# A change to a kernel

A Trainium2 kernel in raw Bass. Each change is traced through the code before it is run; then its result is given, and at the end why.

## The inputs

From the reference program:

~~~python
kernel_name = 'mk_dlrm_tower_d1_rec_r8_d3adf9'
~~~

The reference program's inputs, by name, type and shape:

~~~text
dense_ctx: float32 [1024, 16]
ids: int32 [1024, 39]
tbl_0: float32 [12500, 16]
tbl_1: float32 [125000, 16]
tbl_2: float32 [1250, 16]
tbl_3: float32 [1000, 16]
tbl_4: float32 [1250, 16]
tbl_5: float32 [1250, 16]
tbl_6: float32 [1000, 16]
tbl_7: float32 [1000, 16]
tbl_8: float32 [125000, 16]
tbl_9: float32 [12500, 16]
tbl_10: float32 [1250, 16]
tbl_11: float32 [1250, 16]
tbl_12: float32 [1000, 16]
tbl_13: float32 [12500, 16]
tbl_14: float32 [125000, 16]
tbl_15: float32 [125000, 16]
tbl_16: float32 [12500, 16]
tbl_17: float32 [125000, 16]
tbl_18: float32 [12500, 16]
tbl_19: float32 [1250, 16]
tbl_20: float32 [1250, 16]
tbl_21: float32 [1250, 16]
tbl_22: float32 [1000, 16]
tbl_23: float32 [12500, 16]
tbl_24: float32 [1000, 16]
tbl_25: float32 [125000, 16]
tbl_26: float32 [1250, 16]
tbl_27: float32 [1250, 16]
tbl_28: float32 [12500, 16]
tbl_29: float32 [12500, 16]
tbl_30: float32 [125000, 16]
tbl_31: float32 [1250, 16]
tbl_32: float32 [125000, 16]
tbl_33: float32 [12500, 16]
tbl_34: float32 [125000, 16]
tbl_35: float32 [12500, 16]
tbl_36: float32 [1000, 16]
tbl_37: float32 [125000, 16]
tbl_38: float32 [12500, 16]
W_top1: float32 [272, 512]
b_top1: float32 [512]
W_top2: float32 [512, 256]
b_top2: float32 [256]
W_top3: float32 [256, 1]
L0_rec_W0: float32 [1521, 128]
L0_rec_W1: float32 [4992, 128]
~~~

## The kernel

This version passes the check below.

~~~python
from contextlib import ExitStack
import numpy as np
import concourse.bass as bass
import concourse.mybir as mybir
FIELDS, DIM, BATCH, OUT = 39, 16, 1024, 128
TILE = 128
TILES, PAIRS = BATCH // TILE, BATCH // TILE // 2
CHUNKS = 4
COLS = TILE * DIM // CHUNKS
OFFSETS = list(range(1, 20)) + [0]
SLOTS = [3] * 6 + [2]
STEPS = len(SLOTS)
ROWS = [s * FIELDS for s in SLOTS]
STACK = 3 * FIELDS
GROUP = 128 // DIM
GROUPS = 4
PART = 32
EXT = FIELDS + 1
PAIR = 2 * TILE
CTX, H1, H2 = 16, 512, 256
Z_RING = 4
SUM_AT = [(n // 24, n // 6 % 4, n % 6) for n in range(6, 30)]
TOP_AT = [(1, 1, 2), (1, 1, 4), (1, 2, 2), (1, 2, 4), (1, 3, 2), (1, 3, 3), (1, 3, 4)]
SPLIT_AT = [(2, 2), (2, 4), (2, 6), (3, 0)]
def build(nc, dense_t, ids, tables, w0_mn, w0_nm, w1, wt1, bt1, wt2, bt2, wt3,
          pick, ident, mask, out):
    f32, f32r, bf16, i32 = mybir.dt.float32, mybir.dt.float32r, mybir.dt.bfloat16, mybir.dt.int32
    ALU, ACT = mybir.AluOpType, mybir.ActivationFunctionType
    with ExitStack() as ctx:
        def sbuf(name, shape, dt=f32):
            return ctx.enter_context(nc.sbuf_tensor(name, shape, dt))
        def sem(name):
            return ctx.enter_context(nc.semaphore(name))
        w0_sb = sbuf("w0_sb", [STACK, STEPS, OUT])
        w0_other = sbuf("w0_other", [STACK, STEPS, OUT])
        w0_hi = sbuf("w0_hi", [STACK, STEPS, OUT], f32r)
        w0_lo = sbuf("w0_lo", [STACK, STEPS, OUT], f32r)
        w1_sb = sbuf("w1_sb", [OUT, FIELDS, OUT])
        wt1_sb = sbuf("wt1_sb", [128, 2, H1])
        wt1_ctx = sbuf("wt1_ctx", [CTX, H1])
        wt2_sb = sbuf("wt2_sb", [128, H1 // 128, H2])
        wt3_sb = sbuf("wt3_sb", [128, H2 // 128])
        bt1_sb = sbuf("bt1_sb", [128, H1 // 128])
        bt2_sb = sbuf("bt2_sb", [128, H2 // 128])
        pick_in_sb = sbuf("pick_in_sb", [STACK, len(OFFSETS) * FIELDS + STACK])
        pick_all = sbuf("pick_all", [STACK, len(OFFSETS) * FIELDS + STACK], bf16)
        pick_sb = pick_all[:, 0:len(OFFSETS) * FIELDS]
        copies_sb = pick_all[:, len(OFFSETS) * FIELDS:]
        ident_sb = sbuf("ident_sb", [128, 128])
        ident_bf = sbuf("ident_bf", [128, 128], bf16)
        mask_sb = sbuf("mask_sb", [128, GROUP])
        ids_sb = sbuf("ids_sb", [TILE, TILES, FIELDS], i32)
        ids_now = sbuf("ids_now", [TILE, 2, FIELDS], i32)
        rows_sb = sbuf("rows_sb", [TILE, 2, FIELDS * DIM])
        parts_sb = sbuf("parts_sb", [TILE, DIM, STACK], bf16)
        rest_sb = sbuf("rest_sb", [TILE, DIM, FIELDS])
        gate_sb = sbuf("gate_sb", [1, 2])
        xt_sb = sbuf("xt_sb", [STACK, 2, TILE, DIM], bf16)
        a_sb = sbuf("a_sb", [STACK, 2, COLS])
        z_sb = sbuf("z_sb", [STACK, Z_RING, COLS])
        z_hi = sbuf("z_hi", [STACK, Z_RING, COLS], f32r)
        z_lo = sbuf("z_lo", [STACK, Z_RING, COLS], f32r)
        x1t_sb = sbuf("x1t_sb", [OUT, COLS])
        x1g_sb = sbuf("x1g_sb", [128, GROUPS, OUT])
        xd_sb = sbuf("xd_sb", [128, 2, GROUPS, GROUP, EXT])
        g_sb = sbuf("g_sb", [OUT, 2, EXT, PAIR])
        z2_sb = sbuf("z2_sb", [OUT, PAIR])
        ctx_sb = sbuf("ctx_sb", [CTX, PAIR])
        h1_sb = sbuf("h1_sb", [128, H1 // 128, PAIR])
        h2_sb = sbuf("h2_sb", [128, H2 // 128, PAIR])
        y_sb = sbuf("y_sb", [1, PAIRS, PAIR])
        ring = [ctx.enter_context(nc.psum_tensor(f"ring{k}", [128, COLS], f32)) for k in range(3)]
        acc = [ctx.enter_context(nc.psum_tensor(f"acc{k}", [128, COLS], f32)) for k in range(2)]
        turn = ctx.enter_context(nc.psum_tensor("turn", [128, COLS], f32))
        g_ps = ctx.enter_context(nc.psum_tensor("g_ps", [128, COLS], f32))
        top_ps = ctx.enter_context(nc.psum_tensor("top_ps", [128, COLS], f32))
        turn_bf = turn[:, :].bitcast(bf16)
        ids_in = sem("ids_in")
        pick_in = sem("pick_in")
        pick_ready = sem("pick_ready")
        w0_in = sem("w0_in")
        mask_in = sem("mask_in")
        top_in = sem("top_in")
        bias_in = sem("bias_in")
        ctx_in = sem("ctx_in")
        ident_bf_ready = sem("ident_bf_ready")
        w0_folded = sem("w0_folded")
        mask_set = sem("mask_set")
        ids_copied = sem("ids_copied")
        gate_passed = sem("gate_passed")
        gathered = [sem("gathered_even"), sem("gathered_odd")]
        split_step = sem("split_step")
        xt_turned = sem("xt_turned")
        xt_ready = sem("xt_ready")
        a_picked = sem("a_picked")
        a_ready = sem("a_ready")
        b_picked = sem("b_picked")
        z_ready = sem("z_ready")
        zh_ready = sem("zh_ready")
        zl_ready = sem("zl_ready")
        w0_done = sem("w0_done")
        x1t_ready = sem("x1t_ready")
        x1_turned = sem("x1_turned")
        x1g_ready = sem("x1g_ready")
        xg_picked = sem("xg_picked")
        xd_ready = sem("xd_ready")
        g_done = sem("g_done")
        g_ready = sem("g_ready")
        top_done = sem("top_done")
        top_ready = sem("top_ready")
        stored = sem("stored")
        def wait(engine, semaphore, value):
            if isinstance(value, int) and value <= 0:
                return
            engine.wait_ge(semaphore, value)
        def by_pairs(engine, pair):
            pair(0, True, False)
            with engine.Fori(1, PAIRS - 1) as i:
                pair(i, False, False)
            pair(PAIRS - 1, False, True)
        block = ctx.enter_context(nc.Block())
        @block.sync
        def _(sp):
            full = STEPS - 1
            sp.dma_start(ids_sb[:, :, :], ids.rearrange("(t p) f -> p t f", p=TILE)).then_inc(ids_in, 16)
            sp.dma_start(ident_sb[:, :], ident).then_inc(mask_in, 16)
            sp.dma_start(mask_sb[:, :], mask).then_inc(mask_in, 16)
            sp.dma_start(pick_in_sb[:, :], pick).then_inc(pick_in, 16)
            for weights, dst in ((w0_mn, w0_sb), (w0_nm, w0_other)):
                sp.dma_start(dst[:, 0:full, :],
                             weights[0:full * STACK, :].rearrange("(t p) o -> p t o", p=STACK)).then_inc(w0_in, 16)
                left = weights.shape[0] - full * STACK
                sp.dma_start(dst[0:left, full, :], weights[full * STACK:, :]).then_inc(w0_in, 16)
            sp.dma_start(w1_sb[:, :, :], w1.rearrange("(m n) o -> n m o", n=OUT)).then_inc(top_in, 16)
            sp.dma_start(wt1_sb[:, :, :], wt1[0:2 * OUT, :].rearrange("(c p) h -> p c h", p=128)).then_inc(top_in, 16)
            sp.dma_start(wt1_ctx[:, :], wt1[2 * OUT:, :]).then_inc(top_in, 16)
            sp.dma_start(wt2_sb[:, :, :], wt2.rearrange("(c p) h -> p c h", p=128)).then_inc(top_in, 16)
            sp.dma_start(wt3_sb[:, :], wt3).then_inc(top_in, 16)
            sp.dma_start(bt1_sb[:, :], bt1).then_inc(bias_in, 16)
            sp.dma_start(bt2_sb[:, :], bt2).then_inc(bias_in, 16)
            def pair(j):
                wait(sp, top_done, 8 * j - 3)
                sp.dma_start(ctx_sb[:, :], dense_t[:, bass.ds(j * PAIR, PAIR)]).then_inc(ctx_in, 16)
            pair(0)
            with sp.Fori(1, PAIRS) as j:
                pair(j)
            sp.wait_ge(top_ready, 8 * PAIRS + 1)
            sp.dma_start(out, y_sb[:, :, :].rearrange("p j b -> p (j b)")).then_inc(stored, 16)
            sp.wait_ge(stored, 16)
        @block.gpsimd
        def _(pool):
            nc.gpsimd.memset(gate_sb[:, :], 0.0).then_inc(gate_passed, 1)
            pool.wait_ge(ids_in, 16)
            def pair(i, first, last):
                for u in range(2):
                    t = 2 * i + u
                    wait(pool, gathered[u], 16 * FIELDS * i)
                    nc.gpsimd.tensor_copy(ids_now[:, u, :], ids_sb[:, bass.ds(t, 1), :].rearrange(
                        "p t f -> p (t f)")).then_inc(ids_copied, 1)
                    pool.wait_ge(gate_passed, t + 1)
                    wait(pool, split_step, 4 * (t - 2) + 2)
                    pool.wait_ge(ids_copied, t + 1)
                    nc.gpsimd.tensor_tensor(gate_sb[:, 1:2], gate_sb[:, 0:1], gate_sb[:, 0:1],
                                            ALU.add).then_inc(gate_passed, 1)
                    for f in range(FIELDS):
                        nc.gpsimd.indirect_dma_start(
                            rows_sb[:, u, f * DIM:(f + 1) * DIM], None, tables[f],
                            bass.IndirectOffsetOnAxis(ap=ids_now[:, u, f:f + 1], axis=0)).then_inc(gathered[u], 16)
            by_pairs(pool, pair)
        @block.vector
        def _(dve):
            full = STEPS - 1
            dve.wait_ge(w0_in, 64)
            nc.vector.tensor_tensor(w0_sb[:, 0:full, :], w0_sb[:, 0:full, :], w0_other[:, 0:full, :],
                                    ALU.add).then_inc(w0_folded, 1)
            nc.vector.tensor_tensor(w0_sb[0:FIELDS, full, :], w0_sb[0:FIELDS, full, :],
                                    w0_other[0:FIELDS, full, :], ALU.add).then_inc(w0_folded, 1)
            dve.wait_ge(w0_folded, 2)
            nc.vector.tensor_copy(w0_hi[:, 0:full, :], w0_sb[:, 0:full, :]).then_inc(w0_folded, 1)
            nc.vector.tensor_copy(w0_hi[0:ROWS[full], full, :], w0_sb[0:ROWS[full], full, :]).then_inc(w0_folded, 1)
            dve.wait_ge(w0_folded, 4)
            nc.vector.tensor_tensor(w0_lo[:, 0:full, :], w0_sb[:, 0:full, :], w0_hi[:, 0:full, :].bitcast(f32),
                                    ALU.subtract).then_inc(w0_folded, 1)
            nc.vector.tensor_tensor(w0_lo[0:ROWS[full], full, :], w0_sb[0:ROWS[full], full, :],
                                    w0_hi[0:ROWS[full], full, :].bitcast(f32), ALU.subtract).then_inc(w0_folded, 1)
            dve.wait_ge(mask_in, 32)
            nc.vector.tensor_copy(ident_bf[:, :], ident_sb[:, :]).then_inc(ident_bf_ready, 1)
            dve.wait_ge(pick_in, 16)
            nc.vector.tensor_copy(pick_all[:, :], pick_in_sb[:, :]).then_inc(pick_ready, 1)
            for half in range(2):
                for g in range(GROUPS):
                    nc.vector.tensor_copy(xd_sb[:, half, g, :, FIELDS], mask_sb[:, :]).then_inc(mask_set, 1)
            def split(t, u, step):
                rows = rows_sb[:, u, :].rearrange("p (m d) -> p d m", d=DIM)
                part = [parts_sb[:, :, k * FIELDS:(k + 1) * FIELDS] for k in range(3)]
                if step == 0:
                    dve.wait_ge(gathered[u], 8 * FIELDS * (t - u + 2))
                    wait(dve, xt_turned, 2 * t)
                    nc.vector.tensor_copy(part[0], rows).then_inc(split_step, 1)
                    return
                dve.wait_ge(split_step, 4 * t + step)
                if step == 1:
                    nc.vector.tensor_tensor(rest_sb[:, :, :], rows, part[0], ALU.subtract).then_inc(split_step, 1)
                elif step == 2:
                    nc.vector.tensor_copy(part[1], rest_sb[:, :, :]).then_inc(split_step, 1)
                else:
                    nc.vector.tensor_tensor(part[2], rest_sb[:, :, :], part[1], ALU.subtract).then_inc(split_step, 1)
            def product(c, q, s):
                rows, slot = ROWS[s], (q * STEPS + s) % Z_RING
                if s == 0:
                    dve.wait_ge(a_ready, c + 1)
                dve.wait_ge(b_picked, STEPS * c + s + 1)
                wait(dve, zl_ready, STEPS * c + s - Z_RING + 1)
                where = ring[(0, 1, 2, 0, 1, 0, 1)[s]]
                nc.vector.tensor_tensor(z_sb[0:rows, slot, :], where[0:rows, :], a_sb[0:rows, q % 2, :],
                                        ALU.mult).then_inc(z_ready, 1)
            def rest(c, q, s):
                rows, slot = ROWS[s], (q * STEPS + s) % Z_RING
                dve.wait_ge(zh_ready, STEPS * c + s + 1)
                wait(dve, w0_done, STEPS * c + s - Z_RING + 1)
                nc.vector.tensor_tensor(z_lo[0:rows, slot, :], z_sb[0:rows, slot, :],
                                        z_hi[0:rows, slot, :].bitcast(f32), ALU.subtract).then_inc(zl_ready, 1)
            def diagonal(c, q, half):
                if half == 0:
                    dve.wait_ge(xg_picked, c + 1)
                    wait(dve, g_done, GROUPS * (c - 1))
                g0, shape = 2 * half, [128, 2, GROUP, FIELDS]
                x = ring[2][:, g0 * FIELDS:(g0 + 2) * FIELDS].rearrange("p (g m) -> p g m", g=2)
                nc.vector.tensor_tensor(
                    xd_sb[:, q % 2, g0:g0 + 2, :, 0:FIELDS], x.unsqueeze(2).to_broadcast(shape),
                    mask_sb[:, :].unsqueeze(1).unsqueeze(3).to_broadcast(shape), ALU.mult).then_inc(xd_ready, 1)
            def chunk(t, u, q, first_tile, last_tile, carried):
                c = CHUNKS * t + q
                for s in range(STEPS):
                    product(c, q, s)
                    if s >= 2:
                        rest(c, q, s - 2)
                    elif carried:
                        rest(c - 1, (q - 1) % CHUNKS, s + 5)
                    if q < 3 and s == 6:
                        diagonal(c, q, 0)
                    if s == 0 and q > 0:
                        diagonal(c - 1, q - 1, 1)
                    if q == 3 and s in (3, 4):
                        diagonal(c, q, s - 3)
                    if (q, s) in SPLIT_AT and not (first_tile or last_tile):
                        split(t + 1, 1 - u, SPLIT_AT.index((q, s)))
            def pair(i, first, last):
                for u in range(2):
                    for q in range(CHUNKS):
                        chunk(2 * i + u, u, q, first and u == 0, last and u == 1, not (first and q == 0))
                    if first and u == 0:
                        for s in (5, 6):
                            rest(3, 3, s)
                        for step in range(4):
                            split(1, 1, step)
            for step in range(4):
                split(0, 0, step)
            by_pairs(dve, pair)
            for s in (5, 6):
                rest(CHUNKS * TILES - 1, 3, s)
        @block.scalar
        def _(act):
            act.wait_ge(bias_in, 32)
            nc.scalar.copy(y_sb[:, 0, 0:1], bt1_sb[0:1, 0:1]).then_inc(top_ready, 1)
            def keep_xt(t, u, half):
                act.wait_ge(xt_turned, 2 * t + half + 1)
                if half == 0:
                    wait(act, xg_picked, CHUNKS * (t - 1))
                nc.scalar.copy(xt_sb[:, u, :, 8 * half:8 * half + 8],
                               turn_bf[0:STACK, :].rearrange("k (d b) -> k b d", d=8)).then_inc(xt_ready, 1)
            def keep_a(c, q):
                act.wait_ge(a_picked, c + 1)
                wait(act, z_ready, STEPS * (c - 1))
                nc.scalar.copy(a_sb[:, q % 2, :], ring[2][0:STACK, :]).then_inc(a_ready, 1)
            def keep_zh(c, q, s):
                rows, slot = ROWS[s], (q * STEPS + s) % Z_RING
                act.wait_ge(z_ready, STEPS * c + s + 1)
                wait(act, w0_done, STEPS * c + s - Z_RING + 1)
                nc.scalar.copy(z_hi[0:rows, slot, :], z_sb[0:rows, slot, :]).then_inc(zh_ready, 1)
            def keep_x1t(c, q):
                act.wait_ge(w0_done, STEPS * (c + 1))
                wait(act, x1_turned, c)
                nc.scalar.copy(x1t_sb[:, :], acc[q % 2][:, :]).then_inc(x1t_ready, 1)
            def keep_x1g(c):
                act.wait_ge(x1_turned, c + 1)
                wait(act, g_done, GROUPS * c)
                nc.scalar.copy(x1g_sb[:, :, :], turn[:, :].rearrange("p (g n) -> p g n", g=GROUPS)
                               ).then_inc(x1g_ready, 1)
            def keep_g(i, u, q, g):
                act.wait_ge(g_done, GROUPS * (CHUNKS * (2 * i + u) + q) + g + 1)
                b0 = u * TILE + (q * GROUPS + g) * GROUP
                nc.scalar.copy(g_sb[:, bass.ds(i % 2, 1), :, b0:b0 + GROUP].rearrange("n s m b -> n (s b) m"),
                               g_ps[:, 0:GROUP * EXT].rearrange("n (b m) -> n b m", m=EXT)).then_inc(g_ready, 1)
            def keep_top(j, k):
                act.wait_ge(top_done, 8 * j + k + 1)
                if k == 0:
                    nc.scalar.copy(z2_sb[:, :], top_ps[:, 0:PAIR]).then_inc(top_ready, 1)
                elif k < 5:
                    nc.scalar.activation(h1_sb[:, k - 1, :], top_ps[:, 0:PAIR], ACT.Relu,
                                         bias=bt1_sb[:, k - 1:k]).then_inc(top_ready, 1)
                elif k < 7:
                    nc.scalar.activation(h2_sb[:, k - 5, :], top_ps[:, 0:PAIR], ACT.Relu,
                                         bias=bt2_sb[:, k - 5:k - 4]).then_inc(top_ready, 1)
                else:
                    nc.scalar.copy(y_sb[:, bass.ds(j, 1), :].rearrange("p j b -> p (j b)"),
                                   top_ps[0:1, 0:PAIR]).then_inc(top_ready, 1)
            def place(i, u, q, back):
                n = CHUNKS * u + q - back
                return (i if n >= 0 else i - 1), n // CHUNKS % 2, n % CHUNKS
            def chunk(i, u, q, first, last):
                t = 2 * i + u
                c = CHUNKS * t + q
                first_tile, last_tile = first and u == 0, last and u == 1
                turns_xt = q == 3 and not (first_tile or last_tile)
                has_before = not (first_tile and q == 0)
                carried = not (first and q == 0)
                tower = {s: TOP_AT.index((u, q, s)) + 1 for s in range(STEPS) if (u, q, s) in TOP_AT and not first}
                keep_zh(c, q, 0)
                if carried and not (first_tile and q == 1):
                    keep_g(*place(i, u, q, 2), 3)
                keep_zh(c, q, 1)
                if carried:
                    keep_x1t(c - 1, (q - 1) % CHUNKS)
                keep_zh(c, q, 2)
                if has_before:
                    keep_x1g(c - 1)
                if (u, q) == (1, 1) and not first:
                    keep_top(i - 1, 0)
                keep_zh(c, q, 3)
                if turns_xt:
                    keep_xt(t + 1, 1 - u, 0)
                if q < 3:
                    keep_a(c + 1, q + 1)
                keep_zh(c, q, 4)
                if has_before:
                    keep_g(*place(i, u, q, 1), 0)
                if turns_xt:
                    keep_xt(t + 1, 1 - u, 1)
                if 2 in tower:
                    keep_top(i - 1, tower[2])
                keep_zh(c, q, 5)
                if has_before:
                    keep_g(*place(i, u, q, 1), 1)
                if 3 in tower:
                    keep_top(i - 1, tower[3])
                keep_zh(c, q, 6)
                if turns_xt:
                    keep_a(c + 1, 0)
                if has_before:
                    keep_g(*place(i, u, q, 1), 2)
                if 4 in tower:
                    keep_top(i - 1, tower[4])
            def finish_chunk(i, u, q):
                c = CHUNKS * (2 * i + u) + q
                keep_g(*place(i, u, q, 1), 3)
                keep_x1t(c, q)
            def pair(i, first, last):
                for u in range(2):
                    for q in range(CHUNKS):
                        chunk(i, u, q, first, last)
                    if first and u == 0:
                        finish_chunk(0, 0, 3)
                        keep_xt(1, 1, 0)
                        keep_xt(1, 1, 1)
                        keep_a(CHUNKS, 0)
            keep_xt(0, 0, 0)
            keep_xt(0, 0, 1)
            keep_a(0, 0)
            by_pairs(act, pair)
            finish_chunk(PAIRS - 1, 1, 3)
            keep_x1g(CHUNKS * TILES - 1)
            for g in range(GROUPS):
                keep_g(PAIRS - 1, 1, 3, g)
            for k in range(8):
                keep_top(PAIRS - 1, k)
        @block.tensor
        def _(pe):
            def turn_xt(t, half):
                if half == 0:
                    pe.wait_ge(split_step, 4 * t + 4)
                    wait(pe, x1g_ready, 4 * t - 1)
                else:
                    pe.wait_ge(xt_ready, 2 * t + 1)
                for d in range(8):
                    last = nc.tensor.transpose(turn_bf[0:STACK, d * TILE:(d + 1) * TILE],
                                               parts_sb[:, 8 * half + d, :], ident_bf[:, :])
                last.then_inc(xt_turned, 1)
            def chunk_of_x(u, q):
                return xt_sb[:, u, PART * q:PART * (q + 1), :].rearrange("k b d -> k (b d)")
            def pick_a(u, q):
                nc.tensor.matmul(ring[2][0:STACK, :], copies_sb, chunk_of_x(u, q),
                                 start=True, stop=True).then_inc(a_picked, 1)
            def pick_b(u, q, s):
                k0 = sum(ROWS[:s])
                nc.tensor.matmul(ring[(0, 1, 2, 0, 1, 0, 1)[s]][0:ROWS[s], :], pick_sb[:, k0:k0 + ROWS[s]],
                                 chunk_of_x(u, q), start=True, stop=True).then_inc(b_picked, 1)
            def weigh(c, q, s):
                pe.wait_ge(zl_ready, STEPS * c + s + 1)
                if s == 0:
                    wait(pe, x1t_ready, c - 1)
                rows, slot = ROWS[s], (q * STEPS + s) % Z_RING
                terms = [(w0_lo, z_hi), (w0_hi, z_hi), (w0_hi, z_lo)]
                for n, (w, z) in enumerate(terms):
                    last = nc.tensor.matmul(acc[q % 2][:, :], w[0:rows, s, :], z[0:rows, slot, :],
                                            start=(s == 0 and n == 0), stop=(s == STEPS - 1 and n == 2))
                last.then_inc(w0_done, 1)
            def pick_x(u, q):
                for g in range(GROUPS):
                    b0 = (q * GROUPS + g) * GROUP
                    last = nc.tensor.matmul(ring[2][:, g * FIELDS:(g + 1) * FIELDS],
                                            xt_sb[:, u, b0:b0 + GROUP, :].rearrange("k b d -> k (b d)"),
                                            pick_sb[:, (len(OFFSETS) - 1) * FIELDS:], start=True, stop=True)
                last.then_inc(xg_picked, 1)
            def turn_x1(c, q, xt_halves):
                pe.wait_ge(x1t_ready, c + 1)
                if q == 3:
                    wait(pe, xt_ready, xt_halves)
                else:
                    wait(pe, x1g_ready, c)
                for g in range(GROUPS):
                    last = nc.tensor.transpose(turn[:, g * OUT:(g + 1) * OUT],
                                               x1t_sb[:, g * 128:(g + 1) * 128], ident_sb[:, :])
                last.then_inc(x1_turned, 1)
            def g_group(c, q, g):
                if g == 0:
                    pe.wait_ge(x1g_ready, c + 1)
                if g % 2 == 0:
                    pe.wait_ge(xd_ready, 2 * c + g // 2 + 1)
                wait(pe, g_ready, GROUPS * c + g)
                nc.tensor.matmul(g_ps[:, 0:GROUP * EXT], x1g_sb[:, g, :],
                                 xd_sb[:, q % 2, g, :, :].rearrange("p b m -> p (b m)"),
                                 start=True, stop=True).then_inc(g_done, 1)
            def sum_x2(j, m0, m1):
                if m0 == 0:
                    pe.wait_ge(top_ready, 8 * j + 1)
                    pe.wait_ge(g_ready, 8 * GROUPS * (j + 1))
                for m in range(m0, m1):
                    last = nc.tensor.matmul(top_ps[:, 0:PAIR], w1_sb[:, m, :], g_of(j, m),
                                            start=(m == 0), stop=(m == FIELDS - 1))
                if m1 == FIELDS:
                    last.then_inc(top_done, 1)
            def g_of(j, m):
                return g_sb[:, bass.ds(j % 2, 1), m, :].rearrange("n s b -> n (s b)")
            def top(j, k):
                pe.wait_ge(top_ready, 8 * j + k + 1)
                dst = top_ps[:, 0:PAIR]
                if k < 5:
                    if k == 1:
                        pe.wait_ge(ctx_in, 16 * (j + 1))
                    h = slice((k - 1) * 128, k * 128)
                    terms = [(wt1_sb[:, 0, h], g_of(j, FIELDS)), (wt1_sb[:, 1, h], z2_sb[:, :]), (wt1_ctx[:, h], ctx_sb[:, :])]
                elif k < 7:
                    h = slice((k - 5) * 128, (k - 4) * 128)
                    terms = [(wt2_sb[:, n, h], h1_sb[:, n, :]) for n in range(H1 // 128)]
                else:
                    dst = top_ps[0:1, 0:PAIR]
                    terms = [(wt3_sb[:, n:n + 1], h2_sb[:, n, :]) for n in range(H2 // 128)]
                for n, (w, x) in enumerate(terms):
                    last = nc.tensor.matmul(dst, w, x, start=(n == 0), stop=(n == len(terms) - 1))
                last.then_inc(top_done, 1)
            def chunk(i, u, q, first, last):
                t = 2 * i + u
                c = CHUNKS * t + q
                first_tile, last_tile = first and u == 0, last and u == 1
                nxt_u, nxt_q = (u, q + 1) if q < 3 else (1 - u, 0)
                alone = q == 3 and (first_tile or last_tile)
                has_before = not (first_tile and q == 0)
                def side(s):
                    if has_before and s == 0:
                        turn_x1(c - 1, (q - 1) % 4, 2 * t + 2)
                    if has_before and s >= 2 and s < 6:
                        g_group(c - 1, (q - 1) % 4, s - 2)
                    if q == 3 and not alone and s in (1, 2):
                        turn_xt(t + 1, s - 1)
                    if (u, q, s) in SUM_AT and not first:
                        n = SUM_AT.index((u, q, s))
                        sum_x2(i - 1, n * FIELDS // len(SUM_AT), (n + 1) * FIELDS // len(SUM_AT))
                    if (u, q, s) in TOP_AT and not first:
                        top(i - 1, TOP_AT.index((u, q, s)) + 1)
                for s in range(STEPS):
                    if s == 0:
                        pe.wait_ge(z_ready, STEPS * c + 1)
                        pick_b(u, q, 3)
                    elif s == 1:
                        pe.wait_ge(z_ready, STEPS * c + 2)
                        pick_b(u, q, 4)
                    elif s == 2:
                        pe.wait_ge(z_ready, STEPS * c + 3)
                        if q < 3:
                            pick_a(u, q + 1)
                        else:
                            pick_x(u, q)
                        pe.wait_ge(z_ready, STEPS * c + 4)
                        pick_b(u, q, 5)
                    elif s == 3:
                        pe.wait_ge(z_ready, STEPS * c + 5)
                        pick_b(u, q, 6)
                    elif s == 4 and not alone:
                        if q < 3:
                            pe.wait_ge(a_ready, c + 2)
                            pick_x(u, q)
                        else:
                            pe.wait_ge(xd_ready, 2 * (c + 1))
                            pe.wait_ge(xt_ready, 2 * t + 4)
                            pick_a(nxt_u, nxt_q)
                        pe.wait_ge(z_ready, STEPS * c + 6)
                        pick_b(nxt_u, nxt_q, 0)
                    elif s == 5 and not alone:
                        pe.wait_ge(z_ready, STEPS * c + 7)
                        pick_b(nxt_u, nxt_q, 1)
                    elif s == 6 and not alone:
                        if q < 3:
                            pe.wait_ge(xd_ready, 2 * (c + 1))
                        else:
                            pe.wait_ge(a_ready, c + 2)
                        pick_b(nxt_u, nxt_q, 2)
                    if s:
                        side(s - 1)
                    weigh(c, q, s)
                side(STEPS - 1)
            def begin(t, u):
                pe.wait_ge(xt_ready, 2 * t + 2)
                wait(pe, xd_ready, 2 * CHUNKS * t)
                pick_a(u, 0)
                wait(pe, z_ready, STEPS * CHUNKS * t)
                pick_b(u, 0, 0)
                pick_b(u, 0, 1)
                pe.wait_ge(a_ready, CHUNKS * t + 1)
                pick_b(u, 0, 2)
            def pair(i, first, last):
                for u in range(2):
                    for q in range(CHUNKS):
                        chunk(i, u, q, first, last)
                    if first and u == 0:
                        turn_xt(1, 0)
                        turn_xt(1, 1)
                        begin(1, 1)
            pe.wait_ge(ident_bf_ready, 1)
            turn_xt(0, 0)
            turn_xt(0, 1)
            pe.wait_ge(pick_ready, 1)
            pe.wait_ge(w0_folded, 6)
            pe.wait_ge(mask_set, 2 * GROUPS)
            pe.wait_ge(top_in, 80)
            begin(0, 0)
            by_pairs(pe, pair)
            turn_x1(CHUNKS * TILES - 1, 3, 0)
            for g in range(GROUPS):
                g_group(CHUNKS * TILES - 1, 3, g)
            sum_x2(PAIRS - 1, 0, FIELDS)
            for k in range(1, 8):
                top(PAIRS - 1, k)
def _constants():
    pick = np.zeros((3, FIELDS, len(OFFSETS), FIELDS), np.float32)
    for n, k in enumerate(OFFSETS):
        for m in range(FIELDS):
            pick[:, (m + k) % FIELDS, n, m] = 1
    copies = np.zeros((3, FIELDS, 3, FIELDS), np.float32)
    for m in range(FIELDS):
        copies[:, m, :, m] = 1
    mask = np.zeros((GROUP, DIM, GROUP), np.float32)
    for b in range(GROUP):
        mask[b, :, b] = 1
    return {"pick": np.concatenate([pick.reshape(STACK, -1), copies.reshape(STACK, -1)], 1),
            "ident": np.eye(128, dtype=np.float32), "mask": mask.reshape(128, GROUP)}
def kernel(**inputs):
    import concourse.bacc as _bacc
    from concourse.bass_utils import run_bass_kernel_spmd as _run
    nc = _bacc.Bacc("TRN2", target_bir_lowering=False, num_devices=1)
    w0 = np.asarray(inputs["L0_rec_W0"]).reshape(FIELDS, FIELDS, OUT)
    m = np.arange(FIELDS)
    arrays = {
        "in_dense_t": np.ascontiguousarray(np.asarray(inputs["dense_ctx"]).T),
        "in_ids": np.asarray(inputs["ids"]),
        "in_w0_mn": np.concatenate([w0[m, (m + k) % FIELDS] for k in OFFSETS]),
        "in_w0_nm": np.concatenate([w0[(m + k) % FIELDS, m] for k in OFFSETS if k]),
        "in_w1": np.asarray(inputs["L0_rec_W1"]),
        "in_wt1": np.asarray(inputs["W_top1"]), "in_bt1": np.asarray(inputs["b_top1"]).reshape(-1, 128).T,
        "in_wt2": np.asarray(inputs["W_top2"]), "in_bt2": np.asarray(inputs["b_top2"]).reshape(-1, 128).T,
        "in_wt3": np.asarray(inputs["W_top3"]).reshape(-1, 128).T,
    }
    arrays.update({f"in_{n}": a for n, a in _constants().items()})
    arrays.update({f"in_tbl_{f}": np.asarray(inputs[f"tbl_{f}"]) for f in range(FIELDS)})
    arrays = {n: np.ascontiguousarray(a) for n, a in arrays.items()}
    ap = {n[3:]: nc.dram_tensor(n, a.shape, mybir.dt.from_np(a.dtype), kind="ExternalInput").ap()
          for n, a in arrays.items()}
    out = nc.dram_tensor("out_y", (1, BATCH), mybir.dt.float32, kind="ExternalOutput").ap()
    build(nc, ap["dense_t"], ap["ids"], [ap[f"tbl_{f}"] for f in range(FIELDS)], ap["w0_mn"], ap["w0_nm"],
          ap["w1"], ap["wt1"], ap["bt1"], ap["wt2"], ap["bt2"], ap["wt3"],
          ap["pick"], ap["ident"], ap["mask"], out)
    r = _run(nc, [arrays], core_ids=[0])
    return np.asarray(r.results[0]["out_y"]).reshape(BATCH, 1)
~~~

## The check

Each version is built for the chip and then run in the instruction-level simulator with its race detector on. The run must end, and the outputs must be finite and agree with the reference within bounds. A version can fail by a data race, a semaphore race, a deadlock, NaN or inf, wrong values, a read of memory that it has not written, or a refusal by the build. The simulator fills memory that was never written with NaN and refuses most reads of bytes that still belong to an earlier tile.

## Change 1, to the kernel above

~~~diff
--- before.py
+++ after.py
@@ -19,9 +19,10 @@
 PAIR = 2 * TILE
 CTX, H1, H2 = 16, 512, 256
 Z_RING = 4
-SUM_AT = [(n // 24, n // 6 % 4, n % 6) for n in range(6, 30)]
-TOP_AT = [(1, 1, 2), (1, 1, 4), (1, 2, 2), (1, 2, 4), (1, 3, 2), (1, 3, 3), (1, 3, 4)]
-SPLIT_AT = [(2, 2), (2, 4), (2, 6), (3, 0)]
+SUM_AT = [(n // 24, n // 6 % 4, n % 6) for n in range(6, 33)]
+TOP_AT = [(1, 1, 4), (1, 2, 1), (1, 2, 3), (1, 2, 4), (1, 3, 1), (1, 3, 3), (1, 3, 4)]
+SPLIT_AT = {True: [(2, 4), (2, 6), (3, 0), (3, 1)], False: [(1, 2), (1, 4), (1, 6), (2, 0)]}
+TURN_AT = {True: [(3, 2), (3, 3)], False: [(2, 1), (2, 2)]}
 def build(nc, dense_t, ids, tables, w0_mn, w0_nm, w1, wt1, bt1, wt2, bt2, wt3,
           pick, ident, mask, out):
     f32, f32r, bf16, i32 = mybir.dt.float32, mybir.dt.float32r, mybir.dt.bfloat16, mybir.dt.int32
@@ -113,6 +114,8 @@
             if isinstance(value, int) and value <= 0:
                 return
             engine.wait_ge(semaphore, value)
+        def late_a(first, q):
+            return first and q == 3
         def by_pairs(engine, pair):
             pair(0, True, False)
             with engine.Fori(1, PAIRS - 1) as i:
@@ -229,7 +232,7 @@
                 nc.vector.tensor_tensor(
                     xd_sb[:, q % 2, g0:g0 + 2, :, 0:FIELDS], x.unsqueeze(2).to_broadcast(shape),
                     mask_sb[:, :].unsqueeze(1).unsqueeze(3).to_broadcast(shape), ALU.mult).then_inc(xd_ready, 1)
-            def chunk(t, u, q, first_tile, last_tile, carried):
+            def chunk(t, u, q, first, last_tile, carried):
                 c = CHUNKS * t + q
                 for s in range(STEPS):
                     product(c, q, s)
@@ -237,26 +240,23 @@
                         rest(c, q, s - 2)
                     elif carried:
                         rest(c - 1, (q - 1) % CHUNKS, s + 5)
-                    if q < 3 and s == 6:
+                    if late_a(first, q):
+                        if s in (4, 5):
+                            diagonal(c, q, s - 4)
+                    elif s == 6:
                         diagonal(c, q, 0)
-                    if s == 0 and q > 0:
-                        diagonal(c - 1, q - 1, 1)
-                    if q == 3 and s in (3, 4):
-                        diagonal(c, q, s - 3)
-                    if (q, s) in SPLIT_AT and not (first_tile or last_tile):
-                        split(t + 1, 1 - u, SPLIT_AT.index((q, s)))
+                    if s == 0 and carried and not late_a(first, (q - 1) % CHUNKS):
+                        diagonal(c - 1, (q - 1) % CHUNKS, 1)
+                    if (q, s) in SPLIT_AT[first] and not last_tile:
+                        split(t + 1, 1 - u, SPLIT_AT[first].index((q, s)))
             def pair(i, first, last):
                 for u in range(2):
                     for q in range(CHUNKS):
-                        chunk(2 * i + u, u, q, first and u == 0, last and u == 1, not (first and q == 0))
-                    if first and u == 0:
-                        for s in (5, 6):
-                            rest(3, 3, s)
-                        for step in range(4):
-                            split(1, 1, step)
+                        chunk(2 * i + u, u, q, first, last and u == 1, not (first and (u, q) == (0, 0)))
             for step in range(4):
                 split(0, 0, step)
             by_pairs(dve, pair)
+            diagonal(CHUNKS * TILES - 1, 3, 1)
             for s in (5, 6):
                 rest(CHUNKS * TILES - 1, 3, s)
         @block.scalar
@@ -311,46 +311,44 @@
             def chunk(i, u, q, first, last):
                 t = 2 * i + u
                 c = CHUNKS * t + q
-                first_tile, last_tile = first and u == 0, last and u == 1
-                turns_xt = q == 3 and not (first_tile or last_tile)
-                has_before = not (first_tile and q == 0)
-                carried = not (first and q == 0)
-                tower = {s: TOP_AT.index((u, q, s)) + 1 for s in range(STEPS) if (u, q, s) in TOP_AT and not first}
+                last_tile = last and u == 1
+                has_before = not (first and (u, q) == (0, 0))
+                has_two_before = has_before and not (first and (u, q) == (0, 1))
+                with_a = not (last_tile and q == 3)
+                def behind(s):
+                    if (q, s) in TURN_AT[first] and not last_tile:
+                        keep_xt(t + 1, 1 - u, TURN_AT[first].index((q, s)))
+                    if (u, q, s) in TOP_AT and not first:
+                        keep_top(i - 1, TOP_AT.index((u, q, s)) + 1)
                 keep_zh(c, q, 0)
-                if carried and not (first_tile and q == 1):
+                if has_two_before:
                     keep_g(*place(i, u, q, 2), 3)
                 keep_zh(c, q, 1)
-                if carried:
+                if has_before:
                     keep_x1t(c - 1, (q - 1) % CHUNKS)
                 keep_zh(c, q, 2)
                 if has_before:
                     keep_x1g(c - 1)
-                if (u, q) == (1, 1) and not first:
-                    keep_top(i - 1, 0)
                 keep_zh(c, q, 3)
-                if turns_xt:
-                    keep_xt(t + 1, 1 - u, 0)
-                if q < 3:
-                    keep_a(c + 1, q + 1)
+                behind(1)
+                if with_a and not late_a(first, q):
+                    keep_a(c + 1, (q + 1) % CHUNKS)
                 keep_zh(c, q, 4)
                 if has_before:
                     keep_g(*place(i, u, q, 1), 0)
-                if turns_xt:
-                    keep_xt(t + 1, 1 - u, 1)
-                if 2 in tower:
-                    keep_top(i - 1, tower[2])
+                behind(2)
+                if (u, q) == (1, 1) and not first:
+                    keep_top(i - 1, 0)
                 keep_zh(c, q, 5)
                 if has_before:
                     keep_g(*place(i, u, q, 1), 1)
-                if 3 in tower:
-                    keep_top(i - 1, tower[3])
+                behind(3)
                 keep_zh(c, q, 6)
-                if turns_xt:
+                if late_a(first, q):
                     keep_a(c + 1, 0)
                 if has_before:
                     keep_g(*place(i, u, q, 1), 2)
-                if 4 in tower:
-                    keep_top(i - 1, tower[4])
+                behind(4)
             def finish_chunk(i, u, q):
                 c = CHUNKS * (2 * i + u) + q
                 keep_g(*place(i, u, q, 1), 3)
@@ -359,11 +357,6 @@
                 for u in range(2):
                     for q in range(CHUNKS):
                         chunk(i, u, q, first, last)
-                    if first and u == 0:
-                        finish_chunk(0, 0, 3)
-                        keep_xt(1, 1, 0)
-                        keep_xt(1, 1, 1)
-                        keep_a(CHUNKS, 0)
             keep_xt(0, 0, 0)
             keep_xt(0, 0, 1)
             keep_a(0, 0)
@@ -376,10 +369,10 @@
                 keep_top(PAIRS - 1, k)
         @block.tensor
         def _(pe):
-            def turn_xt(t, half):
+            def turn_xt(t, half, c):
                 if half == 0:
                     pe.wait_ge(split_step, 4 * t + 4)
-                    wait(pe, x1g_ready, 4 * t - 1)
+                    wait(pe, x1g_ready, c)
                 else:
                     pe.wait_ge(xt_ready, 2 * t + 1)
                 for d in range(8):
@@ -412,10 +405,10 @@
                                             xt_sb[:, u, b0:b0 + GROUP, :].rearrange("k b d -> k (b d)"),
                                             pick_sb[:, (len(OFFSETS) - 1) * FIELDS:], start=True, stop=True)
                 last.then_inc(xg_picked, 1)
-            def turn_x1(c, q, xt_halves):
+            def turn_x1(c, q, t, first):
                 pe.wait_ge(x1t_ready, c + 1)
-                if q == 3:
-                    wait(pe, xt_ready, xt_halves)
+                if q == TURN_AT[first][0][0]:
+                    wait(pe, xt_ready, 2 * t + 2 if q == 3 else 2 * t + 4)
                 else:
                     wait(pe, x1g_ready, c)
                 for g in range(GROUPS):
@@ -462,22 +455,27 @@
             def chunk(i, u, q, first, last):
                 t = 2 * i + u
                 c = CHUNKS * t + q
-                first_tile, last_tile = first and u == 0, last and u == 1
+                last_tile = last and u == 1
                 nxt_u, nxt_q = (u, q + 1) if q < 3 else (1 - u, 0)
-                alone = q == 3 and (first_tile or last_tile)
-                has_before = not (first_tile and q == 0)
+                more = not (last_tile and q == 3)
+                has_before = not (first and (u, q) == (0, 0))
+                a_late = late_a(first, q)
                 def side(s):
                     if has_before and s == 0:
-                        turn_x1(c - 1, (q - 1) % 4, 2 * t + 2)
+                        turn_x1(c - 1, (q - 1) % 4, t, first)
                     if has_before and s >= 2 and s < 6:
                         g_group(c - 1, (q - 1) % 4, s - 2)
-                    if q == 3 and not alone and s in (1, 2):
-                        turn_xt(t + 1, s - 1)
+                    if (q, s) in TURN_AT[first] and not last_tile:
+                        turn_xt(t + 1, TURN_AT[first].index((q, s)), c)
                     if (u, q, s) in SUM_AT and not first:
                         n = SUM_AT.index((u, q, s))
                         sum_x2(i - 1, n * FIELDS // len(SUM_AT), (n + 1) * FIELDS // len(SUM_AT))
                     if (u, q, s) in TOP_AT and not first:
                         top(i - 1, TOP_AT.index((u, q, s)) + 1)
+                def next_a():
+                    if q == 3:
+                        pe.wait_ge(xt_ready, 2 * t + 4)
+                    pick_a(nxt_u, nxt_q)
                 for s in range(STEPS):
                     if s == 0:
                         pe.wait_ge(z_ready, STEPS * c + 1)
@@ -487,33 +485,32 @@
                         pick_b(u, q, 4)
                     elif s == 2:
                         pe.wait_ge(z_ready, STEPS * c + 3)
-                        if q < 3:
-                            pick_a(u, q + 1)
+                        if a_late or not more:
+                            pick_x(u, q)
                         else:
-                            pick_x(u, q)
+                            next_a()
                         pe.wait_ge(z_ready, STEPS * c + 4)
                         pick_b(u, q, 5)
                     elif s == 3:
                         pe.wait_ge(z_ready, STEPS * c + 5)
                         pick_b(u, q, 6)
-                    elif s == 4 and not alone:
-                        if q < 3:
+                    elif s == 4 and more:
+                        if a_late:
+                            pe.wait_ge(xd_ready, 2 * (c + 1))
+                            next_a()
+                        else:
                             pe.wait_ge(a_ready, c + 2)
                             pick_x(u, q)
+                        pe.wait_ge(z_ready, STEPS * c + 6)
+                        pick_b(nxt_u, nxt_q, 0)
+                    elif s == 5 and more:
+                        pe.wait_ge(z_ready, STEPS * c + 7)
+                        pick_b(nxt_u, nxt_q, 1)
+                    elif s == 6 and more:
+                        if a_late:
+                            pe.wait_ge(a_ready, c + 2)
                         else:
                             pe.wait_ge(xd_ready, 2 * (c + 1))
-                            pe.wait_ge(xt_ready, 2 * t + 4)
-                            pick_a(nxt_u, nxt_q)
-                        pe.wait_ge(z_ready, STEPS * c + 6)
-                        pick_b(nxt_u, nxt_q, 0)
-                    elif s == 5 and not alone:
-                        pe.wait_ge(z_ready, STEPS * c + 7)
-                        pick_b(nxt_u, nxt_q, 1)
-                    elif s == 6 and not alone:
-                        if q < 3:
-                            pe.wait_ge(xd_ready, 2 * (c + 1))
-                        else:
-                            pe.wait_ge(a_ready, c + 2)
                         pick_b(nxt_u, nxt_q, 2)
                     if s:
                         side(s - 1)
@@ -532,20 +529,16 @@
                 for u in range(2):
                     for q in range(CHUNKS):
                         chunk(i, u, q, first, last)
-                    if first and u == 0:
-                        turn_xt(1, 0)
-                        turn_xt(1, 1)
-                        begin(1, 1)
             pe.wait_ge(ident_bf_ready, 1)
-            turn_xt(0, 0)
-            turn_xt(0, 1)
+            turn_xt(0, 0, 0)
+            turn_xt(0, 1, 0)
             pe.wait_ge(pick_ready, 1)
             pe.wait_ge(w0_folded, 6)
             pe.wait_ge(mask_set, 2 * GROUPS)
             pe.wait_ge(top_in, 80)
             begin(0, 0)
             by_pairs(pe, pair)
-            turn_x1(CHUNKS * TILES - 1, 3, 0)
+            turn_x1(CHUNKS * TILES - 1, 3, TILES - 1, False)
             for g in range(GROUPS):
                 g_group(CHUNKS * TILES - 1, 3, g)
             sum_x2(PAIRS - 1, 0, FIELDS)
~~~

### Trace

1. The hunks in order.
 - Constants: `SUM_AT` grows from 24 to 27 places, `TOP_AT` moves, `SPLIT_AT` becomes a dict by `first`, and `TURN_AT` is new (bank `turn`, semaphores `xt_turned`, `xt_ready`).
 - `late_a(first, q)` is true only in pair 0 at q = 3.
 - DVE: `diagonal` and `split` are re-placed (ring[2], `xd_sb`, `parts_sb`, `xd_ready`, `split_step`). The block that split tile 1 after tile 0 goes, and a trailing `diagonal(31, 3, 1)` comes.
 - ACT: `keep_xt` and `keep_top` move into `behind(s)`, `keep_a` changes its condition, and the block after tile 0 goes (`a_ready`, `xt_ready`).
 - PE: `turn_xt` takes `c`, `turn_x1` takes `t, first`, picks are reordered through `next_a`, and the `turn_xt(1, ...)`, `begin(1, 1)` block goes.
 - PE tail: the last `turn_x1` passes `(31, 3, 7, False)`.

2. `SUM_AT`, n = 6..32: the first place is (0,1,0), and the last is 32//24 = 1, 32//6 % 4 = 1, 32 % 6 = 2, so (1,1,2). The 27 slices n*39//27 run from 0 to 39 without a gap. `m1 == FIELDS` holds only at the last, which gives the one `top_done`. `top(i - 1, 1)` sits at (1,1,4) on PE and waits for `top_ready` 8j+2. ACT gives that by `keep_top(i - 1, 0)` before `keep_zh(c, q, 5)`. In between PE needs `weigh(c, q, 4)` and `weigh(c, q, 5)`. `weigh(5)` needs `zl_ready` of step 5, which DVE's `rest` supplies in the next chunk's s = 0 and which needs `keep_zh(5)`. PE calls `side(4)` at s = 5 before `weigh(5)`, and `keep_top(0)` needs only `top_done` from `side(2)`. No cycle; closed.

3. DVE split in pair 0, tile 0: steps at (2,4), (2,6), (3,0), (3,1). Step 0 waits `gathered[1]` >= 8*39*2 = 624, which is 16*39, the full count of tile 1's gathers. It also waits `xt_turned` >= 2, reached by `turn_xt(0, 0, 0)` and `turn_xt(0, 1, 0)`. Later steps wait `4 * t + step`, that is 5, 6, 7. `split_step` reaches 8 at (3,1). Does DVE stall before (3,1)? `product(3, 3, 0)` and `(…, 1)` need picks of ring[0] and ring[1], which PE issues at s = 4 and s = 5 of chunk 2 (`more` is true). They arrive.

4. Pair 0, tile 0, chunks 0 to 2. PE at s = 2 calls `next_a()`, with q < 3 and no extra wait, then at s = 4 waits `a_ready` c+2 and runs `pick_x`. ACT has `keep_a(c + 1, ...)` after `keep_zh(c, q, 3)`. DVE runs `diagonal(c, q, 0)` at s = 6 and half 1 in the next chunk after product 0. PE's `pick_b(nxt_u, nxt_q, 2)` waits `xd_ready` 2(c+1), and half 1 is issued right after `product(c+1, ·, 0)`, which needs only `pick_b(·, 0)` and `a_ready`. Ring[2] passes in order among them; this stretch closes.

5. Pair 0, tile 0, q = 3, c = 3. `late_a(True, 3)` is true, `more` is true, t = 0. PE, by s:
 - s = 0: `pick_b(3)`, weigh 0.
 - s = 1: `pick_b(4)`, `side(0)` = `turn_x1(2, 2, 0, True)`. Its q is 2, not 3, so it waits `x1g_ready` 2. Fine.
 - s = 2: `pick_x`, `pick_b(5)`, `side(1)`: (3,1) is not in `TURN_AT[True]`.
 - s = 3: `pick_b(6)`, `side(2)`: (3,2) is index 0, so `turn_xt(1, 0, 3)` waits `split_step` 8 and `x1g_ready` 3. `keep_x1g(2)` supplies the latter in ACT's chunk 3 before `keep_zh(3)`. Fine; `xt_turned` becomes 3.
 - s = 4: the pick section comes before `if s: side(s - 1)`.

6. What does that s = 4 section wait for? `pe.wait_ge(xd_ready, 2 * (c + 1))` is 8. DVE gives it by `diagonal(c, q, s - 4)` at s = 4 and 5, after products 4 and 5, whose picks were issued at s = 1 and s = 2. But DVE also runs `rest(3, 3, 2)` and `rest(3, 3, 3)` there. The latter waits `w0_done` >= 21+3-4+1 = 21, which is chunk 2's last weigh and done. So `xd_ready` 8 arrives.

7. Then `next_a()` with q == 3 runs `pe.wait_ge(xt_ready, 2 * t + 4)`, here 4. Who raises `xt_ready` to 4? Only `keep_xt` increments it: two in the prologue (value 2), `keep_xt(1, 1, 0)` at ACT's `behind(2)` (value 3), and `keep_xt(1, 1, 1)` at `behind(3)` (value 4). The last begins with `act.wait_ge(xt_turned, 2 * t + half + 1)`, which is 2+1+1 = 4.

8. Who raises `xt_turned` to 4? `turn_xt(1, 1, 3)`, placed by `(q, s) in TURN_AT[first]` with (3,3), thus in `side(3)`. `side(3)` is called at s = 4, after the pick section. PE therefore waits for `xt_ready` 4 before it issues the transposes that ACT needs to produce it. In the old code the turns were at s in (1, 2), so both halves came from `side(1)` and `side(2)` before s = 4.

9. Can another path supply the transposes? The removed block `turn_xt(1, 0); turn_xt(1, 1); begin(1, 1)` has no replacement in pair 0 besides `side`. Each engine's waits and issues stand in one program stream, so PE cannot pass over its own wait. The cycle is PE(`xt_ready` 4) → ACT(`xt_turned` 4) → PE(`side(3)`). It holds on every schedule.

10. Other bodies. In middle pairs the turns sit at (2,1) and (2,2) and `next_a` at q = 3, s = 2, so `xt_ready` is met a chunk earlier. Splits (1,2)..(2,0) precede them. That side is sound.

11. Last pair, last tile, q = 3: `turn_x1(c - 1, 2, 7, False)` matches `TURN_AT[False][0][0]` = 2 and waits `xt_ready` 2*7+4 = 18. `keep_xt` runs twice for each of 8 tiles, 16 in all, because `not last_tile` suppresses the ninth. That wait can never be met, so it is a second hang, independent of the first.

12. Could a race come before step 7? `turn` is written by `turn_xt(1, 0, 3)` after `x1g_ready` 3 says ACT's last read of it has ended. `xt_sb[:, 1]` has no reader of an earlier tile when `keep_xt(1, 1, 0)` writes it. `parts_sb` is rewritten after `xt_turned` 2. For late q = 3, `pick_x` writes ring[2] after `z_ready` of step 2 and diagonal reads it after `xg_picked`. Nothing unordered appears in tile 0.

13. Weighing: the wait in step 7 is met first, in tile 0's fourth chunk, and is certain. The wait for 18 in step 11 would stop the run anyway. No new shape or operand gives the build a reason to refuse. The forecast is a deadlock.

Verdict before the run: it deadlocks (chance of passing: 2 in 100).

### Result

The version deadlocked.

~~~text
DeadlockException: Deadlock detected!
simulate(): machine quiescent with 39 timeline(s) still parked — deadlock:
  core 0 I-1079: parked on SemWait { wait: SyncWait { sync_type: semaphore, id: 119, ant_name: Some("a_ready"), wait_mode: sem_ge_imm, wait_value: Some(5), wait_reg: None }, receive_overhead_ns: 11 }
  core 0 I-2459: parked on SemWait { wait: SyncWait { sync_type: semaphore, id: 130, ant_name: Some("g_done"), wait_mode: sem_ge_imm, wait_value: Some(10), wait_reg: None }, receive_overhead_ns: 8 }
  core 0 I-361: parked on SemWait { wait: SyncWait { sync_type: semaphore, id: 115, ant_name: Some("split_step"), wait_mode: sem_ge_reg, wait_value: None, wait_reg: Some("Pool_tmp_358") }, receive_overhead_ns: 8 }
  core 0 I-4121: parked on SemWait { wait: SyncWait { sync_type: semaphore, id: 117, ant_name: Some("xt_ready"), wait_mode: sem_ge_imm, wait_value: Some(4), wait_reg: None }, receive_overhead_ns: 29 }
[cut]
~~~

## Trying a fix

Steps 7 to 9 found it: `xt_ready` 4 (I-4121) precedes `side(3)`, which also owes `g_done` 10 (I-2459). The turns must move earlier. Step 11's wait for 18 goes too. Chunk 8 also repeats chunk 7's second `diagonal`; limiting the late form to tile 0 prevents that.

~~~diff
--- before.py
+++ after.py
@@ -23,5 +23,5 @@
 TOP_AT = [(1, 1, 4), (1, 2, 1), (1, 2, 3), (1, 2, 4), (1, 3, 1), (1, 3, 3), (1, 3, 4)]
 SPLIT_AT = {True: [(2, 4), (2, 6), (3, 0), (3, 1)], False: [(1, 2), (1, 4), (1, 6), (2, 0)]}
-TURN_AT = {True: [(3, 2), (3, 3)], False: [(2, 1), (2, 2)]}
+TURN_AT = {True: [(3, 1), (3, 2)], False: [(2, 1), (2, 2)]}
 def build(nc, dense_t, ids, tables, w0_mn, w0_nm, w1, wt1, bt1, wt2, bt2, wt3,
           pick, ident, mask, out):
@@ -115,6 +115,6 @@
                 return
             engine.wait_ge(semaphore, value)
-        def late_a(first, q):
-            return first and q == 3
+        def late_a(first, u, q):
+            return first and (u, q) == (0, 3)
         def by_pairs(engine, pair):
             pair(0, True, False)
@@ -241,13 +241,13 @@
                     elif carried:
                         rest(c - 1, (q - 1) % CHUNKS, s + 5)
-                    if late_a(first, q):
+                    if late_a(first, u, q):
                         if s in (4, 5):
                             diagonal(c, q, s - 4)
                     elif s == 6:
                         diagonal(c, q, 0)
-                    if s == 0 and carried and not late_a(first, (q - 1) % CHUNKS):
+                    if s == 0 and carried and not (first and (u, q) == (1, 0)):
                         diagonal(c - 1, (q - 1) % CHUNKS, 1)
-                    if (q, s) in SPLIT_AT[first] and not last_tile:
-                        split(t + 1, 1 - u, SPLIT_AT[first].index((q, s)))
+                    if (q, s) in SPLIT_AT[first and u == 0] and not last_tile:
+                        split(t + 1, 1 - u, SPLIT_AT[first and u == 0].index((q, s)))
             def pair(i, first, last):
                 for u in range(2):
@@ -317,6 +317,6 @@
                 with_a = not (last_tile and q == 3)
                 def behind(s):
-                    if (q, s) in TURN_AT[first] and not last_tile:
-                        keep_xt(t + 1, 1 - u, TURN_AT[first].index((q, s)))
+                    if (q, s) in TURN_AT[first and u == 0] and not last_tile:
+                        keep_xt(t + 1, 1 - u, TURN_AT[first and u == 0].index((q, s)))
                     if (u, q, s) in TOP_AT and not first:
                         keep_top(i - 1, TOP_AT.index((u, q, s)) + 1)
@@ -332,5 +332,5 @@
                 keep_zh(c, q, 3)
                 behind(1)
-                if with_a and not late_a(first, q):
+                if with_a and not late_a(first, u, q):
                     keep_a(c + 1, (q + 1) % CHUNKS)
                 keep_zh(c, q, 4)
@@ -345,5 +345,5 @@
                 behind(3)
                 keep_zh(c, q, 6)
-                if late_a(first, q):
+                if late_a(first, u, q):
                     keep_a(c + 1, 0)
                 if has_before:
@@ -406,8 +406,8 @@
                                             pick_sb[:, (len(OFFSETS) - 1) * FIELDS:], start=True, stop=True)
                 last.then_inc(xg_picked, 1)
-            def turn_x1(c, q, t, first):
+            def turn_x1(c, t, after_xt):
                 pe.wait_ge(x1t_ready, c + 1)
-                if q == TURN_AT[first][0][0]:
-                    wait(pe, xt_ready, 2 * t + 2 if q == 3 else 2 * t + 4)
+                if after_xt:
+                    wait(pe, xt_ready, 2 * t + 4)
                 else:
                     wait(pe, x1g_ready, c)
@@ -460,12 +460,13 @@
                 more = not (last_tile and q == 3)
                 has_before = not (first and (u, q) == (0, 0))
-                a_late = late_a(first, q)
+                a_late = late_a(first, u, q)
+                turns = TURN_AT[first and u == 0]
                 def side(s):
                     if has_before and s == 0:
-                        turn_x1(c - 1, (q - 1) % 4, t, first)
+                        turn_x1(c - 1, t, more and q == turns[0][0] + 1)
                     if has_before and s >= 2 and s < 6:
                         g_group(c - 1, (q - 1) % 4, s - 2)
-                    if (q, s) in TURN_AT[first] and not last_tile:
-                        turn_xt(t + 1, TURN_AT[first].index((q, s)), c)
+                    if (q, s) in turns and not last_tile:
+                        turn_xt(t + 1, turns.index((q, s)), c)
                     if (u, q, s) in SUM_AT and not first:
                         n = SUM_AT.index((u, q, s))
@@ -539,5 +540,5 @@
             begin(0, 0)
             by_pairs(pe, pair)
-            turn_x1(CHUNKS * TILES - 1, 3, TILES - 1, False)
+            turn_x1(CHUNKS * TILES - 1, TILES - 1, False)
             for g in range(GROUPS):
                 g_group(CHUNKS * TILES - 1, 3, g)
~~~

In tile 0 both turns now come from `side(1)` and `side(2)`, before the s = 4 pick, and `split_step` 8 needs only product 1. Chunk 4 turns after PE has passed `xt_ready` 4. Tile 1 takes the steady form, so chunk 8's `diagonal` belongs to it, and the last tile waits on `x1g_ready`. The remaining risk is the moved tower: each `keep_top` must still precede the next `top`, which the recount supports. Chance of passing: 88 in 100.

The patched version passed the check.

The run confirms that every wait can now be met, in the simulator and not on a chip. It tests no hunk alone, so the repairs for the wait of 18 and for chunk 8 rest on the code. The patch cures the faults and gives up tile 1's late splits and turns. The forecast's "`split_step` 8 needs only product 1" is false: `rest(2, 2, 6)` and the earlier splits also precede it.

## Why change 1 failed

The deciding rule is in the code: a stream cannot pass its own wait, so what another engine needs to satisfy it must be issued above it. Before the change tile 0's fourth chunk ran no `turn_xt`, and `turn_xt(1, 0)` and `turn_xt(1, 1)` stood ahead of `begin(1, 1)`. A chip would hang too: the Trainium skill's page "Debugging Trainium Hangs" lists unsatisfiable semaphore waits as a cause.

The trace in hindsight. The forecast was right, and steps 7 and 8 decided it. Step 9's cycle through `xt_turned` exists in the code, but ACT parked earlier, at `keep_g` for chunk 2, g = 1, which comes before `keep_xt(1, 1, 1)`.

Step 2, "In between PE needs `weigh(c, q, 4)` and `weigh(c, q, 5)`": of these two only weigh 4 precedes `side(4)`. The weighs that lie between `side(2)` and `side(4)` are weigh 3 and weigh 4.

Step 8, "In the old code the turns were at s in (1, 2)": this holds for q = 3 of every tile but the first and the last. In tile 0, where the run stopped, `alone` was true and the turns stood in the block after the tile.

Step 4, half 1 "right after `product(c+1, ·, 0)`, which needs only": `rest` for s = 5 lies between, waiting for `zh_ready` 7c+6 and `w0_done` 7c+2, and the product also waits for `zl_ready` 7c+4.

Step 10, "That side is sound": false for the first middle pair. DVE has run both halves of `diagonal(7, 3, ...)` in pair 0, where `late_a(True, 3)` is true. At pair 1's first chunk `first` is False, so `not late_a(first, (q - 1) % CHUNKS)` holds and `diagonal(7, 3, 1)` runs again. It reads `ring[2]` after PE may have overwritten it, and leaves `xd_ready` one too high. The failing run did not reach this. The patched version makes only tile 0's q = 3 late, so that half runs once.

Step 11's second fault holds in the code but was not reached either. The patched version lacks it: `more` is False in the last tile's fourth chunk, so `turn_x1` waits for `x1g_ready`.

To carry over. When a change puts work below a wait in the same engine's stream, by moving the work or the wait, check whether that wait depends on the work, directly or through other engines. For waits with a per-tile count, recompute the count for the last tile, where the producer is suppressed. Where a flag chooses between two schedules, check the first chunk after the flag changes: work carried over from the chunk before must follow that chunk's schedule.
